# A change to a kernel

A Trainium2 kernel in raw Bass. Each change is traced through the code before it is run; then its result is given, and at the end why.

## The inputs

The reference program's inputs, by name, type and shape:

~~~text
L0_attn_x: float32 [1, 2048, 128]
L0_attn_Wq: float32 [128, 1024]
L0_attn_Wk: float32 [128, 1024]
L0_attn_Wv: float32 [128, 1024]
L0_attn_Wo: float32 [1024, 128]
L0_attn_W_feat: float32 [64, 128]
L0_ffn_Wr1: float32 [128, 32]
L0_ffn_br1: float32 [32]
L0_ffn_Wr2: float32 [32, 8]
L0_ffn_br2: float32 [8]
L0_ffn_Ws1: float32 [128, 512]
L0_ffn_bs1: float32 [512]
L0_ffn_Ws2: float32 [512, 128]
L0_ffn_bs2: float32 [128]
L0_ffn_We1: float32 [8, 128, 512]
L0_ffn_be1: float32 [8, 512]
L0_ffn_We2: float32 [8, 512, 128]
L0_ffn_be2: float32 [8, 128]
~~~

## The kernel

This version passes the check below. Parts that the changes do not touch are left out, as marked.

~~~python
from contextlib import ExitStack
import concourse.bass as bass
import concourse.mybir as mybir
F32 = mybir.dt.float32
F32R = mybir.dt.float32r
U32 = mybir.dt.uint32
I32 = mybir.dt.int32
ALU = mybir.AluOpType
ACT = mybir.ActivationFunctionType
AX = mybir.AxisListType
P = 128
HD = 64
NF = 128
HG = 4
NCHUNK = 16
UNIT = 4
TU = UNIT * P
# ... lines 18 to 20 left out
def build(nc, x, Wq, Wk, Wv, Wo, W_feat, Wr1, br1, Wr2, br2, Ws1, bs1, Ws2, bs2, We1, be1, We2, be2, out):
    T, C = x.shape[1], x.shape[2]
    H = Wq.shape[1] // HD
    NG = H // HG
    GW = HG * HD
    NU = NCHUNK // UNIT
    R = Wr1.shape[1]
    E, _, I = We1.shape
    IB = I // P
    TOP = 2
    TILES = TOP * NCHUNK + E - 1
    SHIFT = P.bit_length() - 1
    RING = 3
# ... lines 34 to 36 left out
    x_slots = nc.dram_tensor("x_slots", (TILES * P, C), F32, kind="Internal").ap()
    y_slots = nc.dram_tensor("y_slots", (TILES * P, C), F32, kind="Internal").ap()
    with ExitStack() as ctx:
        def sb(name, shape, dt=F32):
            return ctx.enter_context(nc.sbuf_tensor(name, shape, dt))
        def sem(name):
            return ctx.enter_context(nc.semaphore(name))
        x_sb = sb("x_sb", [P, NCHUNK, C])
        xn = sb("xn", [P, NCHUNK, C])
        xT_hi = sb("xT_hi", [P, T], F32R)
        xT_lo = sb("xT_lo", [P, T], F32R)
# ... lines 48 to 52 left out
        minus_mean = sb("minus_mean", [P, NCHUNK])
        w_raw = sb("w_raw", [P, 3, GW])
# ... lines 55 to 64 stand in the diff
        hid = area[:, 0:2 * I * UNIT].rearrange("p (s b t) -> p s b t", s=2, b=IB)
        v1 = sb("v1", [P, 2, UNIT, HG, EV])
        causal = sb("causal", [P, P])
        den = sb("den", [P, HG])
# ... lines 69 to 72 left out
        small = sb("small", [P, used])
        probs = small[:, places["probs"]].rearrange("p (h q) -> p h q", h=HG)
        k_tok = small[:, places["k_tok"]].rearrange("p (h f) -> p h f", h=HG)
        state = small[:, places["state"]].rearrange("p (s h e) -> p s h e", s=2, h=HG)
        y = small[:, places["y"]].rearrange("p (h d) -> p h d", h=HG)
        yT = small[:, places["yT"]].rearrange("p (b t) -> p b t", b=2)
# ... lines 79 to 85 stand in the diff
        br1_c = sb("br1_c", [R, 1])
        wr2 = sb("wr2", [R + 1, E])
        gate = sb("gate", [P, NCHUNK, E])
# ... lines 89 to 92 left out
        top_e = sb("top_e", [P, NCHUNK, 2])
        tp = sb("tp", [P, 2, NCHUNK])
# ... lines 95 to 101 stand in the diff
        upto = sb("upto", [P, NCHUNK, E])
        count_i = sb("count_i", [P, E], I32)
        tiles_of = sb("tiles_of", [P, E])
        tile_end = sb("tile_end", [P, E])
        slot_base = sb("slot_base", [P, E])
        slot_f = sb("slot_f", [P, TOP, NCHUNK])
        slot = sb("slot", [P, TOP, NCHUNK], U32)
        iota_t = sb("iota_t", [P, TILES, E - 1])
        expert_f = sb("expert_f", [P, TILES])
        expert = sb("expert", [P, TILES], I32)
        wtokT = sb("wtokT", [P, P])
        be2_bd = sb("be2_bd", [P, NCHUNK, C])
        bs2_b = sb("bs2_b", [P, C])
# ... lines 115 to 123 stand in the diff
        got = e1_raw[:, :, :].rearrange("p a (b k c) -> p (a b) k c", b=2, k=TOP)
        bank = [ctx.enter_context(nc.psum_tensor(f"bank{i}", [P, 512], F32)) for i in range(8)]
        PROJ, VY, FEAT, SCORE, KTOK, OUT, STATE = bank[0], bank[1], bank[2:4], bank[4], bank[5], bank[6], bank[7]
# ... lines 127 to 133 stand in the diff
        bd_zero = sem("bd_zero")
        half_done = sem("half_done")
        var_done, eps_done, pow_done, rstd_done = sem("var_done"), sem("eps_done"), sem("pow_done"), sem("rstd_done")
        r_split = sem("r_split")
# ... lines 138 to 140 left out
        e1_split = sem("e1_split")
        xn_done, xn_half_done = sem("xn_done"), sem("xn_half_done")
        xt_ready, xhi_done, xlo_done = sem("xt_ready"), sem("xhi_done"), sem("xlo_done")
        dve = sem("dve")
# ... lines 145 to 151 stand in the diff
        outp_ready, y_done = sem("outp_ready"), sem("y_done")
        vy_ready, v_done, yt_ready, yt_done = sem("vy_ready"), sem("v_done"), sem("yt_ready"), sem("yt_done")
        den_done, lgs_done = sem("den_done"), sem("lgs_done")
        st_ready, st_done, s_added = sem("st_ready"), sem("st_done"), sem("s_added")
        chosen_done, rank_ready, rank_done, slots_done = sem("chosen_done"), sem("rank_ready"), sem("rank_done"), sem("slots_done")
        experts_done, scattered, zeroed = sem("experts_done"), sem("scattered"), sem("zeroed")
        xg_in = [sem(f"xg_in{i}") for i in range(RING)]
        h_ready, h_done = sem("h_ready"), sem("h_done")
        o_ready, o_done = sem("o_ready"), sem("o_done")
        t_placed, t_ready, t_hi, t_lo = sem("t_placed"), sem("t_ready"), sem("t_hi"), sem("t_lo")
        l1_ready, l1_biased, l1_done = sem("l1_ready"), sem("l1_biased"), sem("l1_done")
        ht_ready, ht_done = sem("ht_ready"), sem("ht_done")
        l2_ready, l2_done = sem("l2_ready"), sem("l2_done")
        stored, gathered, combined = sem("stored"), [sem(f"gathered{i}") for i in range(4)], sem("combined")
        g_done, m_done, res_done = sem("g_done"), sem("m_done"), sem("res_done")
        block = ctx.enter_context(nc.Block())
        FEAT_AHEAD, PROJ_AHEAD = 4, 5
        def group_0(step, after, between):
            for i in range(-PROJ_AHEAD, NCHUNK):
                step(0, i, NCHUNK)
                between(i)
            after(0)
        def other_groups(eng, step, after, between, first_chunk):
            end = NG * NCHUNK
            for i in range(-PROJ_AHEAD, 0):
                step(1, i, end)
            first_chunk()
            with eng.Fori(1, NG - 1) as g:
                for i in range(NCHUNK):
                    step(g, i, end)
                after(g)
            for i in range(NCHUNK):
                step(NG - 1, i, end)
                between(i)
            after(NG - 1)
        def proj_bank(i):
            return SCORE if i < 0 and (i + PROJ_AHEAD) % 2 else PROJ
        def ahead(g, i, by, end):
            return i + by >= 0 and not (isinstance(g, int) and g * NCHUNK + i + by >= end)
# ... lines 191 to 193 left out
        def over_tiles(eng, turn):
# ... lines 195 to 197 left out
            with eng.Fori(0, last // RING) as r:
                for k in range(RING):
                    turn(r * RING + k, k)
            for s in range(last, TILES):
                turn(s, s % RING)
# ... lines 203 to 209 stand in the diff
            for u in range(NU):
                sp.dma_start(x_sb[:, u * UNIT:(u + 1) * UNIT, :], x_d[:, u * UNIT:(u + 1) * UNIT, :]).then_inc(x_in[u], 16)
            for j, (src, arrived) in enumerate(((Wq, w_in[0]), (Wk, w_in[1]), (Wv, w_in[2]))):
                sp.dma_start(w_raw[:, j, :], src[:, 0:GW]).then_inc(arrived, 16)
            sp.wait_ge(bd_zero, 1)
            sp.dma_start(wr1[:, 0:R], Wr1).then_inc(r_in, 16)
# ... lines 216 to 246 stand in the diff
                             x_slots[m * per * P:(m + 1) * per * P, :].rearrange("(n p) c -> p n c", p=P)).then_inc(xg_in[m], 16)
            with sp.Fori(1, NG - 1) as g:
                for j, src in enumerate((Wq, Wk, Wv)):
                    sp.wait_ge(w_split[j], g + 1)
                    sp.dma_start(w_raw[:, j, :], src[:, bass.ds((g + 1) * GW, GW)]).then_inc(w_in[j], 16)
            for u in range(NU):
                sp.wait_ge(res_done, u + 1)
                sp.dma_start(out_d[:, u * UNIT:(u + 1) * UNIT, :], x_sb[:, u * UNIT:(u + 1) * UNIT, :]).then_inc(out_done, 16)
            sp.wait_ge(out_done, 16 * NU)
        @block.gpsimd
        def _(pool):
            nc.gpsimd.memset(ident[:, :], 0.0).then_inc(consts_done, 1)
            pool.wait_ge(consts_done, 1)
# ... lines 260 to 274 left out
            for u in range(NU):
                part = slice(u * UNIT, (u + 1) * UNIT)
                pool.wait_ge(var_done, u + 1)
                nc.gpsimd.tensor_scalar(rstd[:, part], mean_var[:, part, 1], LN_EPS, None, ALU.add).then_inc(eps_done, 1)
                pool.wait_ge(eps_done, u + 1)
                nc.gpsimd.tensor_tensor(rstd[:, part], rstd[:, part], minus_half[:, part], ALU.pow).then_inc(pow_done, 1)
            nc.gpsimd.affine_select(out=before[:, :], in_=before[:, :], compare_op=ALU.is_gt, fill=0.0, base=0,
                                    pattern=[[1, P]], channel_multiplier=-1).then_inc(consts_done, 1)
            splits = [0]
            def split(hi, lo, raw):
                nc.gpsimd.tensor_copy(hi, raw).then_inc(hi_done, 1)
                splits[0] += 1
                pool.wait_ge(hi_done, splits[0])
                return nc.gpsimd.tensor_tensor(lo, raw, hi.bitcast(F32), ALU.subtract)
# ... lines 289 to 317 stand in the diff
                nc.tensor.matmul(dst, l_hi, r_hi, start=start, stop=False)
                nc.tensor.matmul(dst, l_hi, r_lo, start=False, stop=False)
                return nc.tensor.matmul(dst, l_lo, r_hi, start=False, stop=stop)
            pe.wait_ge(consts_done, 2)
# ... lines 322 to 328 left out
            def step(g, i, end):
# ... lines 330 to 332 left out
                if attends:
# ... lines 334 to 339 left out
                    if i < NCHUNK - 1:
                        for h in range(HG):
                            last = nc.tensor.transpose(KTOK[:, h * P:(h + 1) * P],
                                                       phi[:, u, 1, h, c * P:(c + 1) * P], ident[:, :])
                        last.then_inc(ktok_ready, 1)
                def feature(h):
# ... lines 346 to 356 stand in the diff
                    if b == 0 and t0 == 0:
# ... lines 358 to 367 stand in the diff
                def values():
                    j = (i + FEAT_AHEAD) % NCHUNK
                    if j == 0:
                        pe.wait_ge(w_split[2], g + (i + FEAT_AHEAD) // NCHUNK + 1)
                    if i > -FEAT_AHEAD:
                        pe.wait_ge(v_done, n + FEAT_AHEAD)
# ... lines 374 to 376 left out
                if i < 0:
                    if g == 0 and i == -PROJ_AHEAD:
                        pe.wait_ge(xlo_done, 1)
                    if g == 0 and i == -PROJ_AHEAD + 1:
                        pe.wait_ge(xlo_done, NU)
# ... lines 382 to 398 stand in the diff
                        pe.wait_ge(v_done, n + UNIT)
                    for h in range(HG):
# ... lines 401 to 428 left out
            def after(g):
                output(g, NCHUNK - 1, OUT)
            def between(i):
                u = i + PROJ_AHEAD
                if u < NU:
                    if u == 0:
                        pe.wait_ge(r_split, 1)
                    if u == NU - 1:
                        pe.wait_ge(rh_done, 1)
                    pe.wait_ge(xlo_done, u + 1)
                    mm3(router_bank[u][:, :], wr1_hi, wr1_lo, xT_hi[:, u * TU:(u + 1) * TU],
                        xT_lo[:, u * TU:(u + 1) * TU]).then_inc(rh_ready, 1)
                if u == NU:
                    pe.wait_ge(half_done, 1)
                    pe.wait_ge(rh_done, NU)
                    for n in range(NCHUNK):
                        last = nc.tensor.matmul(STATE[:, n * E:(n + 1) * E],
                                                hr[:, n * P:(n + 1) * P], wr2[:, :], start=True, stop=True)
                    last.then_inc(lg_ready, 1)
                    pe.wait_ge(lg_done, 1)
                if i == 9:
                    pe.wait_ge(chosen_done, 1)
                    nc.tensor.matmul(KTOK[:, 0:P], before[:, :], wtmp[:, :, :], start=True, stop=True)
                    nc.tensor.matmul(KTOK[:, P:2 * P], ones[:, :], wtmp[:, :, :], start=True,
                                     stop=True).then_inc(rank_ready, 1)
                    pe.wait_ge(rank_done, 1)
            pe.wait_ge(wo_in, 16)
# ... lines 456 to 466 stand in the diff
                for b in range(IB):
                    if u > 0:
# ... lines 469 to 475 stand in the diff
                    shared_first(u + 1)
                pe.wait_ge(h_done, (u + 1) * IB)
                if u >= 2:
                    pe.wait_ge(o_done, u - 1)
                dst = bank[4 + u % 2]
                nc.tensor.matmul(dst[:, :], wtokT[:, :], be2_bd[:, u * UNIT:(u + 1) * UNIT, :], start=True,
                                 stop=False, skip_group_check=True)
                for c in range(UNIT):
                    for b in range(IB):
                        last = nc.tensor.matmul(dst[:, c * P:(c + 1) * P], hid[:, u % 2, b, c * P:(c + 1) * P],
# ... lines 486 to 491 stand in the diff
                return pe.snap(experts[k], min_val=0, max_val=E - 1)
            def turn(s, k):
# ... lines 494 to 498 left out
                if within(s, X_AHEAD):
# ... lines 500 to 502 left out
                    nc.tensor.transpose(bank[3][:, 0:P], x_ring[:, k, :], ident[:, :]).then_inc(t_ready, 1)
                if within(s, L1_AHEAD):
                    kk = (k + L1_AHEAD) % RING
# ... lines 506 to 513 stand in the diff
                    pe.reg_load(experts[k], expert[0:1, bass.ds(s + X_AHEAD, 1)])
                if within(s, 0):
                    pe.wait_ge(ht_done, s + 1)
# ... lines 517 to 521 left out
            pe.wait_ge(l1_done, TILES)
            other_groups(pe, step, after, nothing, lambda: pe.wait_ge(l2_done, TILES))
        @block.scalar
        def _(act):
# ... lines 526 to 549 left out
            def step(g, i, end):
                n = g * NCHUNK + i
                if i in RESPLIT and not isinstance(g, int):
                    j, slots = RESPLIT[i]
                    act.wait_ge(w_in[j], g * 16 + 32)
                    act.wait_ge(vy_ready if j == 2 else proj_ready, g * NCHUNK + slots)
                    nc.scalar.copy(w_hi[:, j, :], w_raw[:, j, :]).then_inc(w_hi_done[j], 1)
                if 0 <= i < NCHUNK - 1:
                    act.wait_ge(ktok_ready, g * (NCHUNK - 1) + (i + 1))
                    nc.scalar.copy(k_tok[:, :, :], KTOK[:, :]).then_inc(ktok_done, 1)
                def features(h):
                    b, u = i % UNIT, (i + FEAT_AHEAD) // UNIT % 2
                    act.wait_ge(feat_ready, n * 2 + (2 * FEAT_AHEAD + h + 1))
                    nc.scalar.activation(phi[:, u, b // 2, b % 2 * 2 + h, :], FEAT[h][:, :], ACT.Exp).then_inc(phi_done, 1)
                def values():
                    act.wait_ge(vy_ready, n + FEAT_AHEAD + 1)
                    if i >= 0:
                        act.wait_ge(yt_ready, n + 1)
                    if i == -FEAT_AHEAD:
# ... lines 569 to 587 stand in the diff
                if i >= 0:
                    act.wait_ge(yt_ready, n + 1)
                    nc.scalar.copy(yT[:, :, :], VY[:, GW:2 * GW]).then_inc(yt_done, 1)
            def after(g):
                pass
            def between(i):
                u = i + PROJ_AHEAD
                if u < NU:
                    act.wait_ge(rh_ready, u + 1)
                    nc.scalar.activation(hr[0:R, u * TU:(u + 1) * TU], router_bank[u][0:R, :], ACT.Relu,
                                         bias=br1_c[:, :]).then_inc(rh_done, 1)
                if i == 2:
                    act.wait_ge(lgs_done, 1)
                    nc.scalar.activation(gate[:, :, :], gate[:, :, :], ACT.Exp).then_inc(ex_done, 1)
                if i == 5:
                    act.wait_ge(d_done, 1)
                    nc.scalar.activation(row2[:, :], row2[:, :], ACT.Exp, scale=0.5).then_inc(e2x_done, 1)
# ... lines 605 to 619 left out
            def turn(s, k):
# ... lines 621 to 626 left out
                if within(s, L1_AHEAD):
                    kk = (k + L1_AHEAD) % RING
                    act.wait_ge(l1_biased, s + (L1_AHEAD + 1))
                    nc.scalar.activation(h_tile[:, kk, :], h_tile[:, kk, :], ACT.Silu).then_inc(l1_done, 1)
            over_tiles(act, turn)
            def gate_steps(i):
                if i == GATE_STEP:
                    act.wait_ge(combined, NCHUNK)
                    nc.scalar.activation(acc[:, :, :], acc[:, :, :], ACT.Silu).then_inc(g_done, 1)
            other_groups(act, step, after, gate_steps, lambda: None)
        @block.vector
        def _(vec):
            chain = [0]
            def link(ins):
# ... lines 641 to 648 stand in the diff
                for n in range(u * UNIT, (u + 1) * UNIT):
                    last = nc.vector.bn_stats(stats[:, n, :], x_sb[:, n, :])
                link(last)
# ... lines 652 to 654 left out
            def scale(u):
                part = slice(u * UNIT, (u + 1) * UNIT)
                vec.wait_ge(pow_done, u + 1)
                nc.vector.scalar_tensor_tensor(minus_mean[:, part], mean_var[:, part, 0], -1.0, rstd[:, part],
                                               ALU.mult, ALU.mult).then_inc(rstd_done, 1)
# ... lines 660 to 663 left out
            def low_part(u):
                vec.wait_ge(xhi_done, u + 1)
                t = slice(u * TU, (u + 1) * TU)
                nc.vector.tensor_tensor(xT_lo[:, t], bank[u][:, :], xT_hi[:, t].bitcast(F32),
                                        ALU.subtract).then_inc(xlo_done, 1)
# ... lines 669 to 677 left out
            vec.wait_ge(w_hi_done[0], 1)
            nc.vector.tensor_tensor(w_lo[:, 0, :], w_raw[:, 0, :], w_hi[:, 0, :].bitcast(F32),
# ... lines 680 to 685 stand in the diff
                                        ALU.subtract).then_inc(w_split[j], 1)
            def step(g, i, end):
                n = g * NCHUNK + i
                if i in RESPLIT and not isinstance(g, int):
                    j = RESPLIT[i][0]
                    vec.wait_ge(w_hi_done[j], g + 2)
                    nc.vector.tensor_tensor(w_lo[:, j, :], w_raw[:, j, :], w_hi[:, j, :].bitcast(F32),
                                            ALU.subtract).then_inc(w_split[j], 1)
                if i >= 0:
                    vec.wait_ge(score_ready, n + 1)
                    nc.vector.tensor_tensor(probs[:, :, :], SCORE[:, :].rearrange("p (h q) -> p h q", q=P),
# ... lines 697 to 705 stand in the diff
                    nc.vector.tensor_scalar(den[:, :], o[:, :, HD], NF * EPS, None, ALU.add).then_inc(den_done, 1)
                    vec.wait_ge(den_done, n * 2 + 1)
                    nc.vector.reciprocal(den[:, :], den[:, :]).then_inc(den_done, 1)
                    vec.wait_ge(den_done, n * 2 + 2)
                    nc.vector.tensor_tensor(y[:, :, :], o[:, :, 0:HD], den[:, :].unsqueeze(2).to_broadcast([P, HG, HD]),
                                            ALU.mult).then_inc(y_done, 1)
                    vec.wait_ge(st_ready, g * (NCHUNK + 1) + (i + 1))
                    if i > 0:
                        gather(i - 1, STATE)
                    if i < NCHUNK - 1:
                        new, old = state[:, (i + 1) % 2, :, :], state[:, i % 2, :, :]
                        delta = STATE[:, 0:HG * EV].rearrange("p (h e) -> p h e", e=EV)
                        if i == 0:
                            nc.vector.tensor_copy(new, delta).then_inc(st_done, 1)
                        else:
                            vec.wait_ge(st_done, g * (NCHUNK - 1) + i)
                            nc.vector.tensor_tensor(new, delta, old, ALU.add).then_inc(st_done, 1)
            def gather(i, src):
                nc.vector.tensor_tensor(s_sum[:, i, :], src[:, 384:384 + C], s_sum[:, i, :], ALU.add).then_inc(s_added, 1)
            def after(g):
                vec.wait_ge(st_ready, g * (NCHUNK + 1) + (NCHUNK + 1))
                gather(NCHUNK - 1, OUT)
# ... lines 728 to 733 stand in the diff
                if i == 1:
                    vec.wait_ge(lg_done, 1)
                    link(nc.vector.tensor_reduce(row1[:, :], gate[:, :, :], AX.X, ALU.max))
                    nc.vector.tensor_tensor(gate[:, :, :], gate[:, :, :], bc(row1[:, :]), ALU.subtract).then_inc(lgs_done, 1)
                if i == 3:
                    vec.wait_ge(ex_done, 1)
# ... lines 740 to 760 left out
                if i == 9:
# ... lines 762 to 781 left out
                    nc.vector.tensor_copy(slot[:, :, :], slot_f[:, :, :]).then_inc(slots_done, 1)
                if i == 10:
                    link(nc.vector.tensor_tensor(iota_t[:, :, :], iota_t[:, :, :],
                                                 tile_end[:, 0:E - 1].unsqueeze(1).to_broadcast([P, TILES, E - 1]), ALU.is_ge))
                    link(nc.vector.tensor_reduce(expert_f[:, :], iota_t[:, :, :], AX.X, ALU.add))
                    nc.vector.tensor_copy(expert[:, :], expert_f[:, :]).then_inc(experts_done, 1)
                    for k in range(TOP):
# ... lines 789 to 801 stand in the diff
                nc.vector.tensor_tensor(acc[:, u * UNIT:(u + 1) * UNIT, :],
# ... lines 803 to 808 stand in the diff
                if within(s, L1_AHEAD):
                    kk = (k + L1_AHEAD) % RING
                    of = nc.vector.value_load(expert[0:1, bass.ds(s + L1_AHEAD, 1)], min_val=0, max_val=E - 1)
                    vec.wait_ge(l1_ready, s + (L1_AHEAD + 1))
                    nc.vector.tensor_tensor(h_tile[:, kk, :], bank[kk][:, :], e1_b[:, bass.ds(of, 1), :], ALU.add).then_inc(l1_biased, 1)
                if within(s, X_AHEAD):
                    vec.wait_ge(t_hi, s + (X_AHEAD + 1))
                    nc.vector.tensor_tensor(xg_lo[:, k, :], bank[3][:, 0:P], xg_hi[:, k, :].bitcast(F32),
                                            ALU.subtract).then_inc(t_lo, 1)
                if within(s, PLACE_AHEAD):
                    nc.vector.tensor_copy(x_ring[:, (k + PLACE_AHEAD) % RING, :],
                                          x_tiles[:, bass.ds(s + PLACE_AHEAD, 1), :]).then_inc(t_placed, 1)
                if within(s, 0):
                    vec.wait_ge(l2_ready, s + 1)
                    nc.vector.tensor_copy(y_tiles[:, bass.ds(s, 1), :], bank[5 + k][:, 0:C]).then_inc(l2_done, 1)
            over_tiles(vec, turn)
            def finish(u):
                part = slice(u * UNIT, (u + 1) * UNIT)
                nc.vector.tensor_tensor(s_sum[:, part, :], s_sum[:, part, :], acc[:, part, :], ALU.mult).then_inc(m_done, 1)
# ... lines 828 to 844 stand in the diff
NAMES = ['L0_attn_x', 'L0_attn_Wq', 'L0_attn_Wk', 'L0_attn_Wv', 'L0_attn_Wo', 'L0_attn_W_feat',
         'L0_ffn_Wr1', 'L0_ffn_br1', 'L0_ffn_Wr2', 'L0_ffn_br2', 'L0_ffn_Ws1', 'L0_ffn_bs1', 'L0_ffn_Ws2',
# ... lines 847 to 861 left out
~~~

## The check

Each version is built for the chip and then run in the instruction-level simulator with its race detector on. The run must end, and the outputs must be finite and agree with the reference within bounds. A version can fail by a data race, a semaphore race, a deadlock, NaN or inf, wrong values, a read of memory that it has not written, or a refusal by the build. The simulator fills memory that was never written with NaN and refuses most reads of bytes that still belong to an earlier tile.

## Change 1, to the kernel above

~~~diff
--- before.py
+++ after.py
@@ -55,10 +55,10 @@
         w_hi = sb("w_hi", [P, 3, GW], F32R)
         w_lo = sb("w_lo", [P, 3, GW], F32R)
         wo = sb("wo", [P, H * HD // P, C])
-        wf_q = sb("wf_q", [P, 2, NF])
-        area = sb("area", [P, 5 * HG * TU])
+        wf_hi = sb("wf_hi", [P, 2, NF], F32R)
+        wf_lo = sb("wf_lo", [P, 2, NF], F32R)
+        area = sb("area", [P, max(4 * HG * TU, 2 * TILES * C)])
         phi = area[:, 0:4 * HG * TU].rearrange("p (u a h t) -> p u a h t", u=2, a=2, h=HG)
-        stack = area[:, 4 * HG * TU:].rearrange("p (s h t) -> p s h t", s=2, h=2)
         hr = area[0:R + 1, 2 * HG * TU:2 * HG * TU + T]
         y_tiles = area[:, 0:TILES * C].rearrange("p (n c) -> p n c", c=C)
         x_tiles = area[:, TILES * C:2 * TILES * C].rearrange("p (n c) -> p n c", c=C)
@@ -79,7 +79,8 @@
         h_tile = small[:, 0:RING * I].rearrange("p (s i) -> p s i", s=RING)
         hT_tile = small[:, RING * I:(RING + 1) * I].rearrange("p (b t) -> p b t", b=IB)
         s_sum = sb("s_sum", [P, NCHUNK, C])
-        wr1 = sb("wr1", [P, P])
+        wr1 = small[:, 0:P]
+        wf_raw = small[:, P:P + 2 * NF].rearrange("p (h f) -> p h f", h=2)
         xg_hi = sb("xg_hi", [P, RING, P], F32R)
         xg_lo = sb("xg_lo", [P, RING, P], F32R)
         wr1_hi, wr1_lo = xg_hi[:, 0, :], xg_lo[:, 0, :]
@@ -95,7 +96,7 @@
         iota_e = sb("iota_e", [P, NCHUNK, E])
         wtok = sb("wtok", [P, NCHUNK, E])
         chosen = sb("chosen", [P, TOP, NCHUNK, E])
-        wtmp = sb("wtmp", [P, NCHUNK, E])
+        wtmp = gate
         before = sb("before", [P, P])
         ones = sb("ones", [P, P])
         ranks = sb("ranks", [P, 2, NCHUNK, E])
@@ -115,9 +116,13 @@
         e1_raw = sb("e1_raw", [P, 2, I])
         e1_hi = sb("e1_hi", [P, E + 1, I], F32R)
         e1_lo = sb("e1_lo", [P, E + 1, I], F32R)
+        EARLY = E + 1 - 4 * TU // I
+        stack_hi = e1_hi[:, EARLY:, :].rearrange("p e i -> p (e i)").rearrange("p (s h t) -> p s h t", s=2, h=2)
+        stack_lo = e1_lo[:, EARLY:, :].rearrange("p e i -> p (e i)").rearrange("p (s h t) -> p s h t", s=2, h=2)
         s1_rows = sb("s1_rows", [P, P])
         s1_b = sb("s1_b", [P, IB])
         e1_b = sb("e1_b", [P, E, I])
+        squares = e1_b[:, 0:2, :]
         e2 = sb("e2", [P, E + 1, IB, C])
         acc = xn
         x_ring = e1_raw[:, 0, 0:RING * C].rearrange("p (s c) -> p s c", c=C)
@@ -127,7 +132,7 @@
         x_in = [sem(f"x_in{i}") for i in range(NU)]
         w_in = [sem("wq_in"), sem("wk_in"), sem("wv_in")]
         wo_in, wf_in = sem("wo_in"), sem("wf_in")
-        r_in, b_in, e2_in, bd_in = sem("r_in"), sem("b_in"), sem("e2_in"), sem("bd_in")
+        r_in, b_in, e2_in, bd_in, e1b_in = sem("r_in"), sem("b_in"), sem("e2_in"), sem("bd_in"), sem("e1b_in")
         e1_in = [sem("e1_in0"), sem("e1_in1")]
         out_done = sem("out_done")
         consts_done = sem("consts_done")
@@ -145,7 +150,9 @@
         rh_ready, rh_done, lg_ready = sem("rh_ready"), sem("rh_done"), sem("lg_ready")
         lg_done, ex_done, d_done, e2x_done = sem("lg_done"), sem("ex_done"), sem("d_done"), sem("e2x_done")
         w_done, wt_ready, wt_done = sem("w_done"), sem("wt_ready"), sem("wt_done")
-        proj_ready, q_copied, q_squared = sem("proj_ready"), sem("q_copied"), sem("q_squared")
+        wf_high, wf_split = sem("wf_high"), sem("wf_split")
+        proj_ready = sem("proj_ready")
+        q_high, q_low, squared, sq_high, sq_half_low, sq_low = sem("q_high"), sem("q_low"), sem("squared"), sem("sq_high"), sem("sq_half_low"), sem("sq_low")
         feat_ready, phi_done = sem("feat_ready"), sem("phi_done")
         score_ready, masked = sem("score_ready"), sem("masked")
         ktok_ready, ktok_done = sem("ktok_ready"), sem("ktok_done")
@@ -203,7 +210,8 @@
         def within(s, by):
             return not isinstance(s, int) or 0 <= s + by < TILES
         RESPLIT = {9: (0, 14), 11: (1, 16), 12: (2, 16)}
-        GATE_STEP = 12
+        GATHERS = {i: (i // 3 * 4 + 2, i // 3 * 4 + 3) if i % 3 == 2 else (i // 3 * 4 + i % 3,) for i in range(NCHUNK // 4 * 3)}
+        GATE_STEP = 13
         ZERO_DMAS = -(-TILES // NCHUNK)
         @block.sync
         def _(sp):
@@ -216,31 +224,37 @@
             sp.dma_start(br1_c[:, :], br1.rearrange("(r a) -> r a", a=1)).then_inc(r_in, 16)
             sp.dma_start(wr2[0:R, :], Wr2).then_inc(r_in, 16)
             sp.dma_start(wr2[R:R + 1, :], br2.rearrange("(a e) -> a e", a=1)).then_inc(r_in, 16)
-            sp.dma_start(wf_q[0:HD, 0, :], W_feat).then_inc(wf_in, 16)
-            sp.dma_start(wf_q[HD:P, 1, :], W_feat).then_inc(wf_in, 16)
+            sp.dma_start(wf_raw[0:HD, 0, :], W_feat).then_inc(wf_in, 16)
+            sp.dma_start(wf_raw[HD:P, 1, :], W_feat).then_inc(wf_in, 16)
             sp.dma_start(wo[:, :, :], Wo.rearrange("(b p) c -> p b c", p=P)).then_inc(wo_in, 16)
             for j, src in enumerate((Wq, Wk, Wv)):
                 sp.wait_ge(w_split[j], 1)
                 sp.dma_start(w_raw[:, j, :], src[:, GW:2 * GW]).then_inc(w_in[j], 16)
+            def first_layer(e):
+                if e >= 2:
+                    sp.wait_ge(e1_split, e - 1)
+                sp.dma_start(e1_raw[:, e % 2, :], Ws1 if e == 0 else We1[e - 1]).then_inc(e1_in[e % 2], 16)
+            first_layer(0)
+            first_layer(1)
             sp.wait_ge(bd_zero, 2)
             slots_by_row = x_slots.rearrange("(p n) c -> p n c", p=P)
             for n in range(0, TILES, NCHUNK):
                 w = min(NCHUNK, TILES - n)
                 sp.dma_start(slots_by_row[:, n:n + w, :], be2_bd[:, 0:w, :]).then_inc(zeroed, 16)
-            for e in range(E + 1):
-                if e >= 2:
-                    sp.wait_ge(e1_split, e - 1)
-                sp.dma_start(e1_raw[:, e % 2, :], Ws1 if e == E else We1[e]).then_inc(e1_in[e % 2], 16)
             sp.dma_start(s1_rows[0:IB, :], bs1.rearrange("(b p) -> b p", p=P)).then_inc(b_in, 16)
             sp.dma_start(bs2_b[:, :], bs2.rearrange("(a c) -> a c", a=1).broadcast_to([P, C])).then_inc(b_in, 16)
-            sp.dma_start(e1_b[:, :, :], be1.rearrange("(a e) i -> a e i", a=1).broadcast_to([P, E, I])).then_inc(b_in, 16)
             sp.dma_start(e2[:, 0:E, :, :], We2.rearrange("e (b p) c -> p e b c", p=P)).then_inc(e2_in, 16)
             sp.dma_start(e2[:, E, :, :], Ws2.rearrange("(b p) c -> p b c", p=P)).then_inc(e2_in, 16)
+            for e in range(2, EARLY + 2):
+                first_layer(e)
             sp.wait_ge(zeroed, 16 * ZERO_DMAS)
             for n in range(NCHUNK):
                 sp.dma_start(be2_bd[n * E:(n + 1) * E, n, :], be2).then_inc(bd_in, 16)
+            for e in range(EARLY + 2, E + 1):
+                first_layer(e)
             sp.wait_ge(scattered, 16 * TOP * NCHUNK)
             sp.wait_ge(s_added, NCHUNK)
+            sp.dma_start(e1_b[:, :, :], be1.rearrange("(a e) i -> a e i", a=1).broadcast_to([P, E, I])).then_inc(e1b_in, 16)
             per = TILES // RING
             for m in range(RING):
                 sp.dma_start(x_tiles[:, m * per:(m + 1) * per, :],
@@ -289,29 +303,74 @@
             pool.wait_ge(r_in, 64)
             split(wr1_hi, wr1_lo, wr1[:, :]).then_inc(r_split, 1)
             nc.gpsimd.memset(v1[:, :, :, :, :], 1.0).then_inc(consts_done, 1)
-            nc.gpsimd.memset(s_sum[:, :, :], 0.0).then_inc(consts_done, 1)
-            nc.gpsimd.memset(be2_bd[:, :, :], 0.0).then_inc(bd_zero, 1)
-            for e in range(E + 1):
+            pool.wait_ge(r_split, 1)
+            pool.wait_ge(consts_done, 5)
+            def step(g, i, end):
+                if ahead(g, i, PROJ_AHEAD, end):
+                    s = (i + PROJ_AHEAD) % 2
+                    slot_end = g * NCHUNK + (i + PROJ_AHEAD + 1)
+                    def low(rows, h):
+                        return nc.gpsimd.tensor_tensor(stack_lo[rows, s, h, :], squares[rows, s, :],
+                                                       stack_hi[rows, s, h, :].bitcast(F32), ALU.subtract)
+                    if not isinstance(slot_end, int) or slot_end > 1:
+                        pool.wait_ge(sq_low, slot_end - 1)
+                    pool.wait_ge(sq_high, slot_end)
+                    low(slice(HD, P), 0).then_inc(sq_half_low, 1)
+                    pool.wait_ge(sq_half_low, slot_end)
+                    low(slice(0, HD), 1).then_inc(sq_low, 1)
+            def scatter(k, n):
+                nc.gpsimd.indirect_dma_start(x_slots, bass.IndirectOffsetOnAxis(ap=slot[:, k, n:n + 1], axis=0),
+                                             xn[:, n, :], None).then_inc(scattered, 16)
+            SCATTER_STEP, PER_STEP = 10, 2
+            def first_layer(e):
                 pool.wait_ge(e1_in[e % 2], 16 * (e // 2 + 1))
                 split(e1_hi[:, e, :], e1_lo[:, e, :], e1_raw[:, e % 2, :]).then_inc(e1_split, 1)
-            pool.wait_ge(slots_done, 1)
-            pool.wait_ge(zeroed, 16 * ZERO_DMAS)
-            for n in range(NCHUNK):
-                for k in range(TOP):
-                    nc.gpsimd.indirect_dma_start(x_slots, bass.IndirectOffsetOnAxis(ap=slot[:, k, n:n + 1], axis=0),
-                                                 xn[:, n, :], None).then_inc(scattered, 16)
+            def between(i):
+                if -1 <= i < EARLY + 1:
+                    pool.wait_ge(sq_low, i + PROJ_AHEAD + 1)
+                if i == -1:
+                    nc.gpsimd.memset(s_sum[:, :, :], 0.0).then_inc(consts_done, 1)
+                    pool.wait_ge(consts_done, 6)
+                if i == 0:
+                    nc.gpsimd.memset(be2_bd[:, :, :], 0.0).then_inc(bd_zero, 1)
+                    pool.wait_ge(bd_zero, 2)
+                if 1 <= i < EARLY + 1:
+                    first_layer(i - 1)
+                    pool.wait_ge(e1_split, i)
+                if i >= SCATTER_STEP:
+                    if i == SCATTER_STEP:
+                        pool.wait_ge(slots_done, 1)
+                        pool.wait_ge(zeroed, 16 * ZERO_DMAS)
+                    first = (i - SCATTER_STEP) * PER_STEP
+                    for n in range(first, min(first + PER_STEP, NCHUNK)):
+                        for k in range(TOP):
+                            scatter(k, n)
+            def after(g):
+                pass
+            group_0(step, after, between)
+            pool.wait_ge(s_added, NCHUNK)
+            pool.wait_ge(sq_low, NCHUNK)
+            for e in range(EARLY, E + 1):
+                first_layer(e)
+                for n in range((NCHUNK - SCATTER_STEP) * PER_STEP, NCHUNK):
+                    if (n - EARLY) % (E + 1 - EARLY) == e - EARLY:
+                        for k in range(TOP):
+                            scatter(k, n)
             by_tile = y_slots.rearrange("(n p) c -> p n c", p=P)
             with pool.Fori(0, TILES // RING) as r:
                 pool.wait_ge(l2_done, r * RING + RING)
                 at = bass.ds(r * RING, RING)
                 nc.gpsimd.dma_start(by_tile[:, at, :], y_tiles[:, at, :]).then_inc(stored, 16)
-            pool.wait_ge(stored, 16 * (TILES // RING))
-            for n in range(NCHUNK):
-                if n >= 4:
-                    pool.wait_ge(combined, n - 3)
-                for k in range(TOP):
-                    nc.gpsimd.indirect_dma_start(got[:, n % 4, k, :], None, y_slots,
-                                                 bass.IndirectOffsetOnAxis(ap=slot[:, k, n:n + 1], axis=0)).then_inc(gathered[n % 4], 16)
+            def gather_chunks(i):
+                for n in GATHERS.get(i, ()):
+                    if n == 0:
+                        pool.wait_ge(stored, 16 * (TILES // RING))
+                    if n >= 4:
+                        pool.wait_ge(combined, n - 3)
+                    for k in range(TOP):
+                        nc.gpsimd.indirect_dma_start(got[:, n % 4, k, :], None, y_slots,
+                                                     bass.IndirectOffsetOnAxis(ap=slot[:, k, n:n + 1], axis=0)).then_inc(gathered[n % 4], 16)
+            other_groups(pool, step, after, gather_chunks, lambda: None)
         @block.tensor
         def _(pe):
             def mm3(dst, l_hi, l_lo, r_hi, r_lo, start=True, stop=True):
@@ -346,11 +405,12 @@
                     j = n + FEAT_AHEAD
                     s = (i + FEAT_AHEAD) % 2
                     if h == 0:
-                        pe.wait_ge(q_squared, j + 1)
+                        pe.wait_ge(q_low, j + 1)
+                        pe.wait_ge(sq_low, j + 1)
                     if not isinstance(j, int) or j > 0:
                         pe.wait_ge(phi_done, j * 2 + (h - 1))
-                    nc.tensor.matmul(FEAT[h][:, :], wf_q[:, h, :], stack[:, s, h, :],
-                                     start=True, stop=True).then_inc(feat_ready, 1)
+                    mm3(FEAT[h][:, :], wf_hi[:, h, :], wf_lo[:, h, :], stack_hi[:, s, h, :],
+                        stack_lo[:, s, h, :]).then_inc(feat_ready, 1)
                 def project():
                     b = (i + PROJ_AHEAD) % UNIT
                     t0 = (i + PROJ_AHEAD) % NCHUNK // UNIT * TU
@@ -358,10 +418,9 @@
                         pe.wait_ge(w_split[0], g + (i + PROJ_AHEAD) // NCHUNK + 1)
                     if b == 2 and t0 == 0:
                         pe.wait_ge(w_split[1], g + (i + PROJ_AHEAD) // NCHUNK + 1)
-                    if i >= 0:
-                        pe.wait_ge(q_copied, n + PROJ_AHEAD)
-                    elif i >= 2 - PROJ_AHEAD:
-                        pe.wait_ge(q_copied, n + PROJ_AHEAD - 1)
+                    if i >= 2 - PROJ_AHEAD:
+                        left = n + (PROJ_AHEAD if i >= 0 else PROJ_AHEAD - 1)
+                        pe.wait_ge(q_low, left)
                     cols = slice(b % 2 * P, b % 2 * P + P)
                     mm3(proj_bank(i)[:, :], w_hi[:, b // 2, cols], w_lo[:, b // 2, cols], xT_hi[:, t0:t0 + TU],
                         xT_lo[:, t0:t0 + TU]).then_inc(proj_ready, 1)
@@ -382,17 +441,17 @@
                     project()
                     if ahead(g, i, FEAT_AHEAD, end):
                         values()
+                elif ahead(g, i, PROJ_AHEAD, end):
+                    project()
                 if ahead(g, i, FEAT_AHEAD, end):
                     if i == -FEAT_AHEAD:
-                        pe.wait_ge(wf_in, 32)
+                        pe.wait_ge(wf_split, 1)
                     feature(0)
                 if attends and i > 0:
                     pe.wait_ge(st_done, g * (NCHUNK - 1) + i)
                     for h in range(HG):
                         nc.tensor.matmul(OUT[:, h * EV:(h + 1) * EV], phi[:, u, 0, h, c * P:(c + 1) * P],
                                          state[:, i % 2, h, :], start=(h == 0), stop=False, skip_group_check=True)
-                if i >= 0 and ahead(g, i, PROJ_AHEAD, end):
-                    project()
                 if attends:
                     pe.wait_ge(masked, n + 1)
                     if c == 0:
@@ -456,11 +515,11 @@
             group_0(step, after, between)
             pe.wait_ge(s_added, NCHUNK)
             pe.wait_ge(w_done, 1)
-            pe.wait_ge(b_in, 48)
+            pe.wait_ge(b_in, 32)
             nc.tensor.transpose(bank[0][:, 0:P], wtok[:, :, :], ident[:, :])
             nc.tensor.transpose(bank[0][:, P:2 * P], s1_rows[:, :], ident[:, :]).then_inc(wt_ready, 1)
             pe.wait_ge(wt_done, 1)
-            pe.wait_ge(e1_split, E + 1)
+            pe.wait_ge(e1_split, 1)
             pe.wait_ge(e2_in, 32)
             pe.wait_ge(bd_in, 16 * NCHUNK)
             def shared_first(u):
@@ -469,7 +528,7 @@
                         pe.wait_ge(h_done, (u - 1) * IB + b + 1)
                     cols = slice(b * P, (b + 1) * P)
                     t = slice(u * TU, (u + 1) * TU)
-                    mm3(bank[b][:, :], e1_hi[:, E, cols], e1_lo[:, E, cols], xT_hi[:, t], xT_lo[:, t]).then_inc(h_ready, 1)
+                    mm3(bank[b][:, :], e1_hi[:, 0, cols], e1_lo[:, 0, cols], xT_hi[:, t], xT_lo[:, t]).then_inc(h_ready, 1)
             shared_first(0)
             for u in range(NU):
                 if u + 1 < NU:
@@ -486,6 +545,7 @@
                                                 e2[:, E, b, :], start=False, stop=(b == IB - 1), skip_group_check=True)
                 last.then_inc(o_ready, 1)
             pe.wait_ge(o_done, NU)
+            pe.wait_ge(e1_split, E + 1)
             pe.wait_ge(experts_done, 1)
             experts = [pe.alloc_register(f"pe_expert{k}") for k in range(RING)]
             def expert_of(k):
@@ -506,8 +566,8 @@
                     if not within(s, X_AHEAD):
                         pe.wait_ge(t_lo, s + (L1_AHEAD + 1))
                     of = expert_of(kk)
-                    mm3(bank[kk][:, :], xg_hi[:, kk, :], xg_lo[:, kk, :], e1_hi[:, bass.ds(of, 1), :],
-                        e1_lo[:, bass.ds(of, 1), :]).then_inc(l1_ready, 1)
+                    mm3(bank[kk][:, :], xg_hi[:, kk, :], xg_lo[:, kk, :], e1_hi[:, 1:, :][:, bass.ds(of, 1), :],
+                        e1_lo[:, 1:, :][:, bass.ds(of, 1), :]).then_inc(l1_ready, 1)
                 if within(s, 0):
                     of = expert_of(k)
                 if within(s, X_AHEAD):
@@ -569,19 +629,20 @@
                         act.wait_ge(consts_done, 5)
                     nc.scalar.copy(v1[:, (i + FEAT_AHEAD) // UNIT % 2, i % UNIT, :, 0:HD],
                                    VY[:, 0:GW].rearrange("p (h d) -> p h d", d=HD)).then_inc(v_done, 1)
-                if i >= 0 and ahead(g, i, FEAT_AHEAD, end):
-                    features(0)
                 if ahead(g, i, PROJ_AHEAD, end):
                     s = (i + PROJ_AHEAD) % 2
-                    act.wait_ge(q_copied, n + PROJ_AHEAD + 1)
-                    nc.scalar.activation(stack[HD:P, s, 0, :], stack[0:HD, s, 0, :], ACT.Square)
-                    nc.scalar.activation(stack[0:HD, s, 1, :], stack[HD:P, s, 1, :], ACT.Square).then_inc(q_squared, 1)
+                    act.wait_ge(proj_ready, n + PROJ_AHEAD + 1)
+                    nc.scalar.activation(squares[HD:P, s, :], proj_bank(i)[0:HD, :], ACT.Square)
+                    nc.scalar.activation(squares[0:HD, s, :], proj_bank(i)[HD:P, :], ACT.Square).then_inc(squared, 1)
+                    act.wait_ge(squared, n + PROJ_AHEAD + 1)
+                    nc.scalar.copy(stack_hi[HD:P, s, 0, :], squares[HD:P, s, :])
+                    nc.scalar.copy(stack_hi[0:HD, s, 1, :], squares[0:HD, s, :]).then_inc(sq_high, 1)
                 if i < 0 and ahead(g, i, FEAT_AHEAD, end):
                     values()
                     if g != 0 and i == -FEAT_AHEAD:
                         act.wait_ge(stored, 16 * (TILES // RING))
+                if ahead(g, i, FEAT_AHEAD, end):
                     features(0)
-                if ahead(g, i, FEAT_AHEAD, end):
                     features(1)
                     if i >= 0:
                         values()
@@ -641,8 +702,8 @@
                 chain[0] += 1
                 ins.then_inc(dve, 1)
                 vec.wait_ge(dve, chain[0])
-            nc.vector.memset(wf_q[HD:P, 0, :], -0.5)
-            nc.vector.memset(wf_q[0:HD, 1, :], -0.5)
+            nc.vector.memset(wf_raw[HD:P, 0, :], -0.5)
+            nc.vector.memset(wf_raw[0:HD, 1, :], -0.5)
             nc.vector.memset(hr[R:R + 1, :], 1.0).then_inc(half_done, 1)
             def moments(u):
                 vec.wait_ge(x_in[u], 16)
@@ -680,6 +741,11 @@
                                     ALU.subtract).then_inc(w_split[0], 1)
             for u in range(1, NU):
                 low_part(u)
+            vec.wait_ge(wf_in, 32)
+            nc.vector.tensor_copy(wf_hi[:, :, :], wf_raw[:, :, :]).then_inc(wf_high, 1)
+            vec.wait_ge(wf_high, 1)
+            nc.vector.tensor_tensor(wf_lo[:, :, :], wf_raw[:, :, :], wf_hi[:, :, :].bitcast(F32),
+                                    ALU.subtract).then_inc(wf_split, 1)
             for j in range(1, 3):
                 vec.wait_ge(w_hi_done[j], 1)
                 nc.vector.tensor_tensor(w_lo[:, j, :], w_raw[:, j, :], w_hi[:, j, :].bitcast(F32),
@@ -697,9 +763,16 @@
                                             causal[:, :].unsqueeze(1).to_broadcast([P, HG, P]), ALU.mult).then_inc(masked, 1)
                 if ahead(g, i, PROJ_AHEAD, end):
                     s = (i + PROJ_AHEAD) % 2
-                    vec.wait_ge(proj_ready, n + PROJ_AHEAD + 1)
-                    nc.vector.tensor_copy(stack[0:HD, s, 0, :], proj_bank(i)[0:HD, :])
-                    nc.vector.tensor_copy(stack[HD:P, s, 1, :], proj_bank(i)[HD:P, :]).then_inc(q_copied, 1)
+                    vec.wait_ge(squared, n + PROJ_AHEAD + 1)
+                    heads = ((slice(0, HD), 0), (slice(HD, P), 1))
+                    for rows, h in heads:
+                        last = nc.vector.tensor_copy(stack_hi[rows, s, h, :], proj_bank(i)[rows, :])
+                    last.then_inc(q_high, 1)
+                    vec.wait_ge(q_high, n + PROJ_AHEAD + 1)
+                    for rows, h in heads:
+                        last = nc.vector.tensor_tensor(stack_lo[rows, s, h, :], proj_bank(i)[rows, :],
+                                                       stack_hi[rows, s, h, :].bitcast(F32), ALU.subtract)
+                    last.then_inc(q_low, 1)
                 if i >= 0:
                     vec.wait_ge(outp_ready, n + 1)
                     o = OUT[:, 0:HG * EV].rearrange("p (h e) -> p h e", e=EV)
@@ -728,6 +801,8 @@
             def bc(a, k=E):
                 return a.unsqueeze(2).to_broadcast([P, NCHUNK, k])
             def between(i):
+                if i == 0:
+                    vec.wait_ge(consts_done, 6)
                 if i == -1:
                     vec.wait_ge(lg_ready, 1)
                     nc.vector.tensor_copy(gate[:, :, :], STATE[:, 0:NCHUNK * E]).then_inc(lg_done, 1)
@@ -789,13 +864,13 @@
                         last = nc.vector.tensor_tensor(chosen[:, k, :, :], chosen[:, k, :, :], bc(tp[:, k, :]), ALU.mult)
                     link(last)
                     nc.vector.tensor_tensor(wtok[:, :, :], chosen[:, 0, :, :], chosen[:, 1, :, :], ALU.add).then_inc(w_done, 1)
-            vec.wait_ge(consts_done, 6)
+            vec.wait_ge(consts_done, 5)
             group_0(step, after, between)
             for j in range(3):
                 vec.wait_ge(w_hi_done[j], 2)
                 nc.vector.tensor_tensor(w_lo[:, j, :], w_raw[:, j, :], w_hi[:, j, :].bitcast(F32),
                                         ALU.subtract).then_inc(w_split[j], 1)
-            vec.wait_ge(b_in, 48)
+            vec.wait_ge(b_in, 32)
             vec.wait_ge(scattered, 16 * TOP * NCHUNK)
             for u in range(NU):
                 vec.wait_ge(o_ready, u + 1)
@@ -803,6 +878,8 @@
                                         bank[4 + u % 2][:, :].rearrange("p (n c) -> p n c", c=C),
                                         bs2_b[:, :].unsqueeze(1).to_broadcast([P, UNIT, C]), ALU.add).then_inc(o_done, 1)
             vec.wait_ge(experts_done, 1)
+            vec.wait_ge(e1b_in, 16)
+            vec.wait_ge(e1_split, E + 1)
             for m in range(RING):
                 vec.wait_ge(xg_in[m], 16)
             def turn(s, k):
@@ -828,17 +905,18 @@
                 vec.wait_ge(m_done, u + 1)
                 nc.vector.tensor_tensor(x_sb[:, part, :], x_sb[:, part, :], s_sum[:, part, :], ALU.add).then_inc(res_done, 1)
             def combine(i):
-                if 1 <= i < 9:
-                    for n in (2 * i - 2, 2 * i - 1):
-                        vec.wait_ge(gathered[n % 4], 16 * TOP * (n // 4 + 1))
-                        link(nc.vector.scalar_tensor_tensor(acc[:, n, :], got[:, n % 4, 0, :], tp[:, 0, n:n + 1],
-                                                            acc[:, n, :], ALU.mult, ALU.add))
-                        nc.vector.scalar_tensor_tensor(acc[:, n, :], got[:, n % 4, 1, :], tp[:, 1, n:n + 1],
-                                                       acc[:, n, :], ALU.mult, ALU.add).then_inc(combined, 1)
-                if i > GATE_STEP:
-                    if i == GATE_STEP + 1:
-                        vec.wait_ge(g_done, 1)
-                    finish(i - GATE_STEP - 1)
+                for n in GATHERS.get(i - 1, ()):
+                    vec.wait_ge(gathered[n % 4], 16 * TOP * (n // 4 + 1))
+                    link(nc.vector.scalar_tensor_tensor(acc[:, n, :], got[:, n % 4, 0, :], tp[:, 0, n:n + 1],
+                                                        acc[:, n, :], ALU.mult, ALU.add))
+                    nc.vector.scalar_tensor_tensor(acc[:, n, :], got[:, n % 4, 1, :], tp[:, 1, n:n + 1],
+                                                   acc[:, n, :], ALU.mult, ALU.add).then_inc(combined, 1)
+                if i == GATE_STEP + 1:
+                    vec.wait_ge(g_done, 1)
+                    finish(0)
+                    finish(1)
+                if i == GATE_STEP + 2:
+                    finish(2)
             other_groups(vec, step, after, combine, lambda: None)
             vec.wait_ge(s_added, NG * NCHUNK)
             finish(NU - 1)
~~~

### Trace

**Step 1. The hunks in order.**
- @55: `wf_q` becomes F32R `wf_hi`/`wf_lo`; `stack` leaves `area`, which is resized.
- @79: `wr1` and new `wf_raw` become views of `small`, columns 0:128 and 128:384.
- @95: `wtmp` aliases `gate`.
- @115: `EARLY`; `stack_hi`/`stack_lo` alias the upper slots of `e1_hi`/`e1_lo`; `squares` aliases `e1_b[:, 0:2, :]`.
- @127, @145: semaphores `e1b_in`, `wf_high`, `wf_split`, `q_high`, `q_low`, `squared`, `sq_high`, `sq_half_low`, `sq_low`.
- @203: `GATHERS`, `GATE_STEP = 13`.
- @216: SP loads reordered; `Ws1` goes to slot 0; the `e1_b` load moves behind `s_added`.
- @289: Pool gains a per-step program writing `stack_lo`; memsets, splits, scatters and gathers are spread over steps.
- @346 to @382: PE features use `mm3`; `project` moves earlier and waits on `q_low`.
- @456 to @506: `b_in` 32, `e1_split` waits, expert slots shifted by one.
- @569: ACT squares out of the projection bank, then copies into `stack_hi`.
- @641 to @697: DVE fills and splits `wf_raw`, writes `stack_hi`/`stack_lo`.
- @728 to @828: `consts_done` waits, `b_in`, `e1b_in`, new `combine`.

**Step 2. Sizes.** `KTOK[:, 0:P]` from `wtmp` gives NCHUNK·E = 128, so E = 8. `bank[kk][:, :]` from one expert gives I = 512, IB = 4. C = 128, TILES = 39, TU = 512. EARLY = 9 − 2048//512 = 5, so the stacks occupy slots 5..8, 2048 elements, matching s·h·t = 2·2·512. `area` is max(8192, 9984) = 9984 floats, 1 KiB smaller. `wf_hi`/`wf_lo` add 1 KiB net over `wf_q`; `wr1` and `wtmp` return 1 KiB. No growth.

**Step 3. `wf_raw` producers and reader.** SP writes two quarters and DVE waits `wf_in` 32. The other two quarters come from `nc.vector.memset(wf_raw[HD:P, 0, :], -0.5)` and its twin, with no increment; the following memset carries `half_done`. The reader is `tensor_copy(wf_hi, wf_raw)` on DVE. Is this same-engine read ordered? Between them `moments` runs `link(last)`, where DVE waits on `dve` for a later DVE instruction, and the DVE queue is strict FIFO. The later `link` closes it. `wf_lo` waits `wf_high` 1.

**Step 4. Reuse of `small[:, 0:384]`.** `places` is left out; whichever of `probs`, `k_tok`, `state`, `y`, `yT` lies there is first written at i ≥ 0. PE waits `r_split` at i = −5 and `wf_split` at i = −4, before any score or transpose of i = 0, and those writers wait on PE increments. The memset of `wr1` is in left-out Pool lines and uses the same name. Both views are released in time.

**Step 5. Projection bank.** ACT reads it after `proj_ready` n+6; DVE reads after `squared` n+6, so the two never overlap. PE's next `project` at i ≥ 0 waits `q_low` n+5, which is the count of projections so far: at n = 0, five, j = 0..4. For i = −3 it waits 1, freeing PROJ of i = −5; i = −4 and −2 use SCORE. The score at i = 0 follows `feature(0)` of i = −2, which waited `q_low` 3, and of i = −1, which waited 4, covering i = −2. At group 1, i = −5 and −4 have no such wait; projections stopped at group 0, i = 10, j = 15, and `feature` waited `q_low` 16. Numbering continues: n = 11 waits `proj_ready` 17.

**Step 6. `squares` and stack slots.** Does ACT overwrite `squares[:, s]` while Pool still reads projection j−2? PE waited `sq_low` j−1 in `feature(0)` of j−2, two steps before or one step before `project` j: j is projected at step j−5, feature j−2 runs at step j−6. `proj_ready` j+1 therefore follows it, and follows the mm3 reads of the same stack slot, since matmuls complete in program order as the Trainium skill's "TensorE: Matmul & The Clock Gate" states; `feature(1)` is in left-out lines of step j−6. Pool reads `stack_hi[HD:P, s, 0]` after `sq_high` slot_end, with both inputs on the same partitions. ACT's copy waits `squared` first.

**Step 7. `e1_split` chain.** SP loads e = 0, 1 freely; e = 2..6 wait 1..5, supplied by Pool `between` i = 1..5 (e = 0..4). e = 7, 8 wait 6, 7, supplied after group 0. Pool waits `e1_in[e % 2]` 16·(e//2+1): e = 7 needs 64, fourth load on semaphore 1; e = 8 needs 80. Each load waits for the split that consumed its predecessor, so no increment is ambiguous. Slots 5..8 are overwritten after `s_added` 16 and `sq_low` 16, after all group 0 features. PE waits `bd_in` 256 after group 0; those DMAs precede e = 7, 8 and need `zeroed` and, behind the loads of e = 2..6, `e1_split` 5. No cycle appears: `zeroed` needs `bd_zero` 2 from Pool at i = 0.

**Step 8. Scatters.** Steps 10..15 cover n = 0..11; e = 5..8 cover n with (n−5)%4 = 0..3, namely 13, 14, 15, 12. Total 32 DMAs, 512, as waited.

**Step 9. `consts_done`.** The `s_sum` memset, increment 6, moves to Pool `between(-1)`. Pool waits 5 before issuing it, so ACT's and DVE's waits on 5 are unambiguous. DVE waits 6 in `between(0)`, before the first `gather` at i = 1. Pool needs only `sq_high` 5 to reach it, which DVE does not block.

**Step 10. `wtmp = gate`.** PE reads it at i = 9 after `chosen_done`. The lines writing `wtmp` and last reading `gate` (740 to 781) are left out.

**Step 11. Group 1 overwriting expert data.** `squares` aliases `e1_b`, the stacks alias experts 4..7. PE waits `l1_done` 39 before `other_groups`; `l1_done` follows `l1_biased`, the last `e1_b` read, and the last L1 matmul. ACT's Square waits on that projection. Is the `e1_b` load ordered after group 0's `squares` reads? SP waits `s_added` 16, downstream of `sq_low` 16 through PE. DVE waits `e1b_in`. Pool's splits precede group 1 through PE's `e1_split` 9. Pool reaches group 1 after its store loop, needing `l2_done` 39, which PE supplies before group 1.

**Step 12. Gathers.** GATHERS: 0→0, 1→1, 2→2,3, 3→4, … 11→14,15. Pool at step 3 waits `combined` 1 (DVE step 1); step 5, n = 6, 7 wait 3, 4 (DVE step 3); step 11, n = 15 waits 12 (DVE step 9). DVE step i needs Pool step i−1 only; Pool needs earlier DVE steps. `combined` 16 arrives at DVE step 12, ACT waits at 13. `got` aliases `e1_raw`, whose readers end before `stored` through PE.

**Step 13. `finish`.** `finish(0)`, `finish(1)` at i = 14 read `s_sum` chunks 0..7, written at steps 1..8; `finish(2)` at 15 reads chunks 8..11, written by step 12. Later semaphore waits on DVE instructions (`den_done`) lie between. `m_done` and `res_done` count 1..4 in order.

**Step 14. Legality.** GpSimd touches SBUF only. DVE subtractions take one PSUM input. ACT writes F32R as it does for `w_hi`. F32R tensors are written as F32R before matmuls read them. The Squares shift partitions as the old ones did, now from PSUM, which the Trainium skill's "PSUM — Partial Sum Buffer" lets ScalarE read.

**Step 15. Weighing.** No certain fault was found. The riskiest new access is ACT rewriting `squares` and `stack_hi` slot s, closed by `pe.wait_ge(sq_low, j + 1)` ahead of the next projection; next is the `e1_hi` alias, closed by `pool.wait_ge(s_added, NCHUNK)`. Residual risk lies in the left-out `gate`/`wtmp` lines and in a race among the many aliases. The version is expected to pass.

Verdict before the run: it passes the check (chance of passing: 66 in 100).

### Result

The version failed with a data race.

~~~text
RaceCondition: Serialization hazard (Pool instruction with Q7 core 4 reading SBUF partitions 64-79 then Pool instruction with Q7 core 0 reading SBUF partitions 64-79): the earlier instruction completes at semaphore $201 >= 32 and engine Pool has only waited for $201 >= 0 when the current instruction issues; two Q7 cores both reading, or both writing, the same 16 SBUF partitions at the same time can corrupt data and hang the Pool engine (seen on trn2 hardware). Make the Pool engine wait for the earlier instruction's completion before it issues the current one.
Earlier instruction:
I-602 :  PL DMACopy out=[dt.float32@e1_raw_set+128:[[1024, 128], [1, 128]]] in=[dt.float32@y_slots_set:[[128, 4992], [1, 128]], dt.uint32@slot_set+16:[[32, 128], [1, 1]], R[Pool_last_index_600]] queue=qPoolDynamic mode=Copy oob_is_err=True cce_op=AluOpType.bypass single_packet=False ant_dge_precooked=False  update:S[gathered0]+=16
Current instruction:
I-605 :  PL TensorTensor wait:S[sq_high]>=55 out=[dt.float32r@e1_lo_set+297472:[[4608, 64], [1, 512]]] in=[dt.float32@e1_b_set+262144:[[4096, 64], [1, 512]], dt.float32@e1_hi_set+297472:[[4608, 64], [1, 512]]] op=AluOpType.subtract  update:S[sq_half_low]++1
~~~

## Trying a fix

The message pairs I-602, the indirect gather for `n = 0, k = 1` (`slot_set+16`, update `gathered0`), with I-605, `low(slice(HD, P), 0)`. The second waits `sq_high` 55 = 3·16 + 1 + 6, so it is step 1 of group 3. The gather reads `slot` over 128 partitions, so core 4 reads 64-79. The subtraction starts at partition 64, so core 0 reads 64-79. Pool has waited for none of the 32 on `gathered0`; only DVE waits for them. Passing `gather_chunks` beside the new `step` to `other_groups` set this off, at every gather up to step 9. A repair can make Pool wait for each step's gathers before the next `low`. The end of `gather_chunks` covers all chunks. Group 0's scatters begin after its last `low`.

~~~diff
--- before.py
+++ after.py
@@ -371,4 +371,6 @@
                         nc.gpsimd.indirect_dma_start(got[:, n % 4, k, :], None, y_slots,
                                                      bass.IndirectOffsetOnAxis(ap=slot[:, k, n:n + 1], axis=0)).then_inc(gathered[n % 4], 16)
+                for n in GATHERS.get(i, ()):
+                    pool.wait_ge(gathered[n % 4], 16 * TOP * (n // 4 + 1))
             other_groups(pool, step, after, gather_chunks, lambda: None)
         @block.tensor
~~~

Each chunk adds 32 to its semaphore, and Pool waits for that full count before the next subtraction at partition 64. The next increments on the same semaphore are issued by Pool after this wait, so the count is not ambiguous. An issued gather needs nothing further from another engine, so no cycle arises. No space is added. The remaining risk is a fault in later last-group steps, such as `combine` or `finish`, hidden until now; it weighs little. Chance of passing: 86 in 100.

The patched version passed the check.

The run confirms that ordering Pool's gathers before the next `low` removes the race; the patched version was not run on a chip. It cures the fault, with slightly more order than needed: the waits after steps 10 and 11 guard no `low`, because `ahead` ends those at i = 10. It gives up the overlap of each gather with Pool's next step. The scatters need no such wait: DVE waits for `scattered` before it supplies `l2_done`.

## Why change 1 failed

The rule that decides the case comes from the message: two Q7 cores may not both read, or both write, the same 16 SBUF partitions at the same time, even where the two instructions share no bytes. The Trainium skill's "GPSIMD Engine Reference" agrees that consecutive Pool instructions are no barrier between cores. Before change 1 the gathers closed the Pool program, so no Pool compute followed them. The message reports corruption and hangs on trn2; the chip case is not run.

The trace in hindsight. Step 12 is where the question was missed. Its counts are right, but what it says of order between the engines is "DVE step i needs Pool step i−1 only; Pool needs earlier DVE steps", a deadlock check. It never looked at the Pool instruction after each gather. Step 6 noted "both inputs on the same partitions", which is true, but said nothing of Pool reads that share partitions and no bytes.

The printed code showed the pattern. `pool.wait_ge(sq_half_low, slot_end)` separates two `low` calls on disjoint rows. In `between`, Pool waits on `sq_low` before its memsets and splits and on `consts_done`, `bd_zero` or `e1_split` after them. These waits fence the 64-partition `low(slice(HD, P), 0)` from its Pool neighbours. In the failing version `gather_chunks` returns with no such wait, and `other_groups` calls `step` next. The patched version adds it.

Step 11 has a slip: DVE increments `l2_done`, and PE supplies `l2_ready`. Step 15's "The version is expected to pass" is false, and its list of risks leaves out the gathers.

To carry over. When a change brings Pool instructions, indirect DMAs included, next to each other, work out which Q7 core serves which 16 partitions in each; in a compute instruction the cores are counted from the operand's start partition. Where two instructions put different cores on the same 16 partitions, both reading or both writing, check that the earlier one's completion is waited for, by Pool or by an engine on which Pool then waits, before the later one issues, even where no bytes are shared.
